# Final layer's output phase and closing layer norm of the GNN: residual add, row statistics and normalisation spread over Pool, Activation and Vector, with four PSUM banks for the output product

A Trainium2 kernel in raw Bass, reviewed for correctness before it was run.

## The reference

~~~python
import numpy as np
import jax
import jax.numpy as jnp
def _softmax(x, axis=-1):
    return jax.nn.softmax(x, axis=axis)
def _gelu(x):
    return jax.nn.gelu(x, approximate=True)
def _silu(x):
    return jax.nn.silu(x)
def _sigmoid(x):
    return jax.nn.sigmoid(x)
def _layernorm(x, axis=-1, eps=1e-05):
    m = jnp.mean(x, axis=axis, keepdims=True)
    v = jnp.var(x, axis=axis, keepdims=True)
    return (x - m) / jnp.sqrt(v + eps)
def _scatter_add(tgt, idx, src, axis=0):
    return tgt.at[idx].add(src)
def _segment_sum(src, seg, n):
    return jax.ops.segment_sum(src, seg, n)
kernel_name = 'mk_gnn_resnorm_d1_gnn_r8_9a40d8'
def setup_inputs(seed: int=0):
    np.random.seed(seed)
    _w = jnp.asarray
    def _rec_inputs():
        import jax
        import jax.numpy as jnp
        _gk = jax.random.key(seed)
        x = -0.0004942 + 1 * jax.random.normal(jax.random.fold_in(_gk, 1), (6250, 128), jnp.float32)
        src = jax.random.randint(jax.random.fold_in(_gk, 2), (100000,), 0, 6250, jnp.int32)
        dst = jax.random.randint(jax.random.fold_in(_gk, 3), (100000,), 0, 6250, jnp.int32)
        _o = jnp.argsort(dst, stable=True)
        src = src[_o]
        dst = dst[_o]
        edge_type_6 = jax.random.randint(jax.random.fold_in(_gk, 12), (100000,), 0, 6, jnp.int32)
        node_type_3 = jax.random.randint(jax.random.fold_in(_gk, 13), (6250,), 0, 3, jnp.int32)
        return (x, src, dst, edge_type_6, node_type_3)
    x, src, dst, edge_type_6, node_type_3 = _rec_inputs()
    def _L0_gnn_setup():
        import jax, jax.numpy as jnp
        import numpy as np
        N, E, D_IN, H, HD = (3750, 30000, 128, 4, 32)
        NT, ET, L = (3, 6, 5)
        D = H * HD
        def typed_linear(x, types, W):
            out = jnp.zeros((x.shape[0], W.shape[-1]), x.dtype)
            for t in range(W.shape[0]):
                out = out + jnp.where((types == t)[:, None], x @ W[t], jnp.float32(0.0))
            return out
        def typed_linear_heads(xe, types, W):
            out = jnp.zeros(xe.shape, xe.dtype)
            for t in range(W.shape[1]):
                yt = jnp.einsum('ehd,hdo->eho', xe, W[:, t])
                out = out + jnp.where((types == t)[:, None, None], yt, jnp.float32(0.0))
            return out
        def hgt_conv(x, src, dst, ntype, etype, Wk, Wq, Wv, Wa, pri, att, msg, skip):
            n = x.shape[0]
            k = typed_linear(x, ntype, Wk).reshape(n, H, HD)
            q = typed_linear(x, ntype, Wq).reshape(n, H, HD)
            v = typed_linear(x, ntype, Wv).reshape(n, H, HD)
            kw = typed_linear_heads(k[src], etype, att)
            a = jnp.sum(kw * q[dst], axis=-1) * pri[:, etype].T / np.float32(np.sqrt(HD))
            amax = jax.ops.segment_max(a, dst, num_segments=n)
            amax = jnp.where(jnp.isfinite(amax), amax, jnp.float32(0.0))
            ae = jnp.exp(a - amax[dst])
            w = ae / jax.ops.segment_sum(ae, dst, num_segments=n)[dst]
            m = typed_linear_heads(v[src], etype, msg) * w[:, :, None]
            h = jax.ops.segment_sum(m, dst, num_segments=n).reshape(n, D)
            h = typed_linear(h, ntype, Wa)
            alpha = jax.nn.sigmoid(skip)[ntype][:, None]
            return h * alpha + x * (jnp.float32(1.0) - alpha)
        key = jax.random.key(seed)
        ks = jax.random.split(key, 12)
        s_in = np.float32(1.0 / np.sqrt(D_IN))
        s_d = np.float32(1.0 / np.sqrt(D))
        s_hd = np.float32(1.0 / np.sqrt(HD))
        return dict(x=jax.random.normal(ks[0], (N, D_IN), jnp.float32), Wk=jax.random.normal(ks[1], (L, NT, D_IN, D), jnp.float32) * s_in, Wq=jax.random.normal(ks[2], (L, NT, D_IN, D), jnp.float32) * s_in, Wv=jax.random.normal(ks[3], (L, NT, D_IN, D), jnp.float32) * s_in, Wa=jax.random.normal(ks[4], (L, NT, D, D), jnp.float32) * s_d, rel_pri=jnp.ones((L, H, ET), jnp.float32), rel_att=jax.random.normal(ks[5], (L, H, ET, HD, HD), jnp.float32) * s_hd, rel_msg=jax.random.normal(ks[6], (L, H, ET, HD, HD), jnp.float32) * s_hd, skip=jnp.ones((L, NT), jnp.float32), src=jax.random.randint(ks[7], (E,), 0, N, jnp.int32), dst=jax.random.randint(ks[8], (E,), 0, N, jnp.int32), ntype=jax.random.randint(ks[9], (N,), 0, NT, jnp.int32), etype=jax.random.randint(ks[10], (E,), 0, ET, jnp.int32))
    _L0_gnn_all = _L0_gnn_setup()
    _L0_gnn_in = {k: v for k, v in _L0_gnn_all.items() if k in ('Wk', 'Wq', 'Wv', 'Wa', 'rel_pri', 'rel_att', 'rel_msg', 'skip')}
    del _L0_gnn_all
    return {'x': x, 'src': src, 'dst': dst, 'edge_type_6': edge_type_6, 'node_type_3': node_type_3, 'L0_gnn_Wk': _L0_gnn_in['Wk'], 'L0_gnn_Wq': _L0_gnn_in['Wq'], 'L0_gnn_Wv': _L0_gnn_in['Wv'], 'L0_gnn_Wa': _L0_gnn_in['Wa'], 'L0_gnn_rel_pri': _L0_gnn_in['rel_pri'], 'L0_gnn_rel_att': _L0_gnn_in['rel_att'], 'L0_gnn_rel_msg': _L0_gnn_in['rel_msg'], 'L0_gnn_skip': _L0_gnn_in['skip']}
def reference(x, src, dst, edge_type_6, node_type_3, L0_gnn_Wk, L0_gnn_Wq, L0_gnn_Wv, L0_gnn_Wa, L0_gnn_rel_pri, L0_gnn_rel_att, L0_gnn_rel_msg, L0_gnn_skip):
    import jax
    import jax.numpy as jnp
    def _L0_gnn_ref(x, Wk, Wq, Wv, Wa, rel_pri, rel_att, rel_msg, skip, src, dst, ntype, etype):
        import jax, jax.numpy as jnp
        import numpy as np
        N, E, D_IN, H, HD = (3750, 30000, 128, 4, 32)
        NT, ET, L = (3, 6, 5)
        D = H * HD
        def typed_linear(x, types, W):
            out = jnp.zeros((x.shape[0], W.shape[-1]), x.dtype)
            for t in range(W.shape[0]):
                out = out + jnp.where((types == t)[:, None], x @ W[t], jnp.float32(0.0))
            return out
        def typed_linear_heads(xe, types, W):
            out = jnp.zeros(xe.shape, xe.dtype)
            for t in range(W.shape[1]):
                yt = jnp.einsum('ehd,hdo->eho', xe, W[:, t])
                out = out + jnp.where((types == t)[:, None, None], yt, jnp.float32(0.0))
            return out
        def hgt_conv(x, src, dst, ntype, etype, Wk, Wq, Wv, Wa, pri, att, msg, skip):
            n = x.shape[0]
            k = typed_linear(x, ntype, Wk).reshape(n, H, HD)
            q = typed_linear(x, ntype, Wq).reshape(n, H, HD)
            v = typed_linear(x, ntype, Wv).reshape(n, H, HD)
            kw = typed_linear_heads(k[src], etype, att)
            a = jnp.sum(kw * q[dst], axis=-1) * pri[:, etype].T / np.float32(np.sqrt(HD))
            amax = jax.ops.segment_max(a, dst, num_segments=n)
            amax = jnp.where(jnp.isfinite(amax), amax, jnp.float32(0.0))
            ae = jnp.exp(a - amax[dst])
            w = ae / jax.ops.segment_sum(ae, dst, num_segments=n)[dst]
            m = typed_linear_heads(v[src], etype, msg) * w[:, :, None]
            h = jax.ops.segment_sum(m, dst, num_segments=n).reshape(n, D)
            h = typed_linear(h, ntype, Wa)
            alpha = jax.nn.sigmoid(skip)[ntype][:, None]
            return h * alpha + x * (jnp.float32(1.0) - alpha)
        h = x
        for l in range(L):
            h = hgt_conv(h, src, dst, ntype, etype, Wk[l], Wq[l], Wv[l], Wa[l], rel_pri[l], rel_att[l], rel_msg[l], skip[l])
        return h
    x = _layernorm(x + _L0_gnn_ref(x, L0_gnn_Wk, L0_gnn_Wq, L0_gnn_Wv, L0_gnn_Wa, L0_gnn_rel_pri, L0_gnn_rel_att, L0_gnn_rel_msg, L0_gnn_skip, src, dst, node_type_3, edge_type_6), axis=-1)
    return x
_drawn_inputs = setup_inputs
def setup_inputs(seed=0):
    import zlib
    import numpy as np
    out = dict(_drawn_inputs(seed))
    spreads = {'L0_gnn_rel_pri': (1.0, 0.6), 'L0_gnn_skip': (1.0, 0.6)}
    factors = {'L0_gnn_Wk': 8.0,
     'L0_gnn_Wq': 8.0,
     'L0_gnn_Wv': 8.0,
     'L0_gnn_Wa': 8.0,
     'L0_gnn_rel_att': 8.0,
     'L0_gnn_rel_msg': 8.0}
    for name, (base, spread) in spreads.items():
        noise = np.random.default_rng([zlib.crc32(name.encode()), seed]).standard_normal(out[name].shape)
        drawn = base * np.exp(spread * noise) if base else spread * noise
        out[name] = jnp.asarray(drawn.astype(out[name].dtype))
    for name, factor in factors.items():
        out[name] = (out[name] * factor).astype(out[name].dtype)
    return out
~~~

## The kernel before

This version passed the check below.

Parts that the change does not touch are left out, as marked.

~~~python
from contextlib import ExitStack
import concourse.bass as bass
from concourse import mybir
F32 = mybir.dt.float32
BF16 = mybir.dt.bfloat16
I32 = mybir.dt.int32
U8 = mybir.dt.uint8
ALU = mybir.AluOpType
ACT = mybir.ActivationFunctionType
AX = mybir.AxisListType.X
P = 128
N, E, D, H, HD = 6250, 100000, 128, 4, 32
NT, ET, L = 3, 6, 5
TILES = -(-N // P)
LAST = N - (TILES - 1) * P
CHUNKS = -(-E // P)
CB = -(-CHUNKS // P)
STEPS = CHUNKS + TILES - 1
QUADS = -(-STEPS // 4)
SP_ = 4 * QUADS
GROUPS = 8
GROUP = P // GROUPS
BS, BQ = 32, 8
BLOCKS = QUADS // BQ
TURNS = BLOCKS // 2
assert BLOCKS * BQ == QUADS and BS * H == P and BS == 4 * BQ
RING = 2 * BQ
LAG = BQ + 4
ITERS = (QUADS - 2 * RING) // RING
assert QUADS == 2 * RING + ITERS * RING
TU = 8
TITERS = (TILES - 1 - 2 * TU) // TU
assert TILES == 2 * TU + TITERS * TU + 1
ROW = 2 * D
AW = D + H
BIG = 1.5e38
NO_DST = 30000.0
EPS = 1e-5
R4 = D // 32
def gnn(nc, x, src, dst, etype, ntype, Wk, Wq, Wv, Wa, pri, att, msg, skip, out):
    table = nc.dram_tensor("table", (TILES * P * ET, ROW), F32, kind="Internal").ap()
    table_bytes = table.rearrange("(o n) c -> o (n c)", o=1).bitcast(U8)
    table_tiles = table.rearrange("(t p e) c -> t p (e c)", p=P, e=ET)
    with ExitStack() as ctx:
        def sb(name, shape, dt=F32):
            return ctx.enter_context(nc.sbuf_tensor(name, shape, dt))
        def sem(name):
            return ctx.enter_context(nc.semaphore(name))
        ps = ctx.enter_context(nc.psum_tensor("ps", [P, 8, 512], F32))
# ... lines 50 to 109 left out
        fade = sb("fade", [P, H])
        flat = rows[:].rearrange("p a b c -> p (a b c)")
        off = [0]
        def carve(*shape):
            n = 1
            for v in shape:
                n *= v
            v = flat[:, off[0]:off[0] + n]
            off[0] += n
            assert off[0] <= RING * 4 * ROW
            return v
        tab = carve(2, ET * ROW).rearrange("p (b e c) -> p b e c", b=2, e=ET)
        kvT = carve(2, 2 * D).rearrange("p (b t c) -> p b t c", b=2, t=2)
        staged = carve(2, D).rearrange("p (b c) -> p b c", b=2)
        staged_h = carve(2, D).rearrange("p (b c) -> p b c", b=2)
        aggT = carve(2, D).rearrange("p (b c) -> p b c", b=2)
        rden = carve(TILES, H).rearrange("p (t c) -> p t c", c=H)
        share = carve(TILES, NT).rearrange("p (t c) -> p t c", c=NT)
        off[0] = RING * 4 * ROW - TILES * P - 2 * NT * D
        FREE_SLOTS = off[0] // (4 * ROW)
        hmT = carve(2, NT * D).rearrange("p (b t c) -> p b t c", b=2, t=NT)
        type_row = carve(TILES, P)
        hT = acc[:, :, 0:D]
        s_load = sem("graph_loaded")
        s_x = sem("x_loaded")
        s_pool0 = sem("constants_ready")
        s_pre = sem("prepare_dve")
        s_prepe = sem("prepare_pe")
        s_w = sem("weights_loaded")
        s_wa = sem("wa_loaded")
        s_phase = sem("phase_ends")
# ... lines 141 to 161 left out
        s_hn = sem("denominators_ready")
        s_g = sem("wa_product")
        s_h = sem("h_updated")
        s_irow = sem("index_row_loaded")
        s_row = [sem(f"rows_staged{g}") for g in range(GROUPS)]
# ... lines 167 to 171 left out
        s_ohT = sem("onehot_copied")
        s_qe = sem("q_expanded")
        s_dot = sem("dots_done")
        s_wm = sem("weighted_ready")
        s_ohf = sem("onehot32_ready")
        s_agg = sem("summed")
        s_add = sem("accumulated")
        s_smp = sem("softmax_products")
        s_smd = sem("softmax_dve")
        s_sme = sem("exp_done")
        s_act = sem("gates_and_roots")
        s_out = sem("out_stored")
        def positions(eng, body):
            for k in range(RING):
                body(k, k, 0, k // BQ)
            with eng.Fori(0, ITERS) as it:
                for k in range(RING):
                    body(it * RING + (RING + k), k, it + 1, it * 2 + (2 + k // BQ))
            for q in range(QUADS - RING, QUADS + LAG + 1):
                body(q, q % RING, q // RING, q // BQ)
        def tiles(eng, body):
            for k in range(TU):
                body(k, k % 2, k // 2)
            with eng.Fori(0, TITERS) as it:
                for k in range(TU):
                    body(it * TU + (TU + k), k % 2, it * (TU // 2) + (TU + k) // 2)
            for k in range(TILES - TU - 1, TILES):
                body(k, k % 2, k // 2)
        def stores_before(l, b, pair):
            return (l * (TILES - TILES // 2 if b == 0 else TILES // 2) + pair) * 16
        def at(i, n=1):
            return bass.ds(i, n)
        def tiles_of(q, engine):
            _, ts = nc.values_load_multi_w_load_instructions(
                tile_of[0:1, at(4 * q, 4)], engines=[engine], min_val=0, max_val=TILES - 1,
                skip_runtime_bounds_check_because="a step's tile counts the tiles 1..TILES-1 that began before it")
            return ts
        def is_first(v, n=1):
            return isinstance(v, int) and v < n
        def beyond(v, total=QUADS):
            return isinstance(v, int) and v >= total
        def summed(q):
            a = q - LAG
            return None if is_first(a, 0) or beyond(a) else a
        def piece(slot, n):
            k = slot % BQ
            return (None, None) if k > 3 or is_first(n) or beyond(n - 1, BLOCKS) else (k, n - 1)
        def is_last(v, total):
            return isinstance(v, int) and v == total - 1
        def hold(eng, semaphore, value):
            eng.wait_ge(semaphore, value)
            eng.sem_inc(s_held, 1)
        def end_phase(eng, number):
            eng.drain().then_inc(s_phase, 1)
            hold(eng, s_phase, 5 * number)
        PER = 2
        def number(l, k):
            return 1 + l * PER + k
        def layers(eng, edges_, output_, project_, between_, last=None):
            end_phase(eng, 1)
            project_(0)
            def one(l, after):
# ... lines 234 to 243 left out
        SM = 4
# ... lines 245 to 260 left out
        def _(sp):
# ... lines 262 to 283 left out
            sp.dma_start(h[:, 0:TILES - 1, :], x[0:(TILES - 1) * P, :].rearrange("(t p) c -> p t c", p=P)
                         ).then_inc(s_x, 16)
            sp.dma_start(h[0:LAST, TILES - 1, :], x[(TILES - 1) * P:N, :]).then_inc(s_x, 16)
            sp.wait_ge(s_x, 32)
            def weights(l):
                for w, d in ((wk, Wk), (wq, Wq), (wv, Wv)):
# ... lines 290 to 292 left out
                for hh in range(H):
                    a, b = HD * hh, HD * hh + HD
                    for w, d in ((attw, att), (msgw, msg)):
                        sp.dma_start(w[a:b, :, :],
                                     d[at(l), hh, :, :, :].rearrange("l t i o -> (l i) t o")).then_inc(s_w, 16)
                sp.dma_start(priw[:], pri[at(l), :, :].broadcast_to((P, H, ET))).then_inc(s_w, 16)
            WN = 16 * (3 * R4 + 2 * H + 1)
            def wa_load(l):
# ... lines 301 to 324 left out
            def to_ring(l, turn):
                for g in range(GROUPS):
                    hold(sp, s_row[g], l * (TURNS * 16 * GROUP) + turn * (16 * GROUP) + 16 * GROUP)
                hold(sp, s_wm, l * QUADS + turn * RING + 1)
                sp.dma_start(rows[:, RING - 1, 3, :], stage[:]).then_inc(s_side, 16)
            def ring_filled(l, turn):
                hold(sp, s_side, l * (TURNS * 16) + turn * 16 + 16)
            def edges_(l):
                index_row(0)
                gather_rows(l, 0)
                with sp.Fori(0, TURNS - 1) as turn:
                    to_ring(l, turn)
                    index_row(turn + 1)
                    ring_filled(l, turn)
                    gather_rows(l, turn + 1)
                to_ring(l, TURNS - 1)
                ring_filled(l, TURNS - 1)
                wa_load(l)
                if not isinstance(l, int):
                    hold(sp, s_qn, l * TILES + TILES)
                    weights(l + 1)
                    hold(sp, s_w, l * WN + 2 * WN)
                hold(sp, s_wa, l * (16 * R4) + 16 * R4)
            def output_(l):
                return
            def project_(l):
                types_load()
                def body(t, b, pair):
                    hold(sp, s_tabk, l * TILES + t + 1)
                    hold(sp, s_tabv, l * TILES + t + 1)
                    sp.dma_start(table_tiles[at(t), :, :].rearrange("t p c -> (t p) c"),
                                 tab[:, b].rearrange("p e c -> p (e c)")).then_inc(s_tabst[b], 16)
                tiles(sp, body)
                for b in range(2):
                    n = TILES - TILES // 2 if b == 0 else TILES // 2
                    hold(sp, s_tabst[b], l * (n * 16) + n * 16)
            def between_(l):
                project_(l + 1)
            sp.wait_ge(s_pool0, 3)
            weights(0)
            sp.wait_ge(s_w, WN)
            def last():
                xin = flat[:, 0:TILES * D].rearrange("p (t c) -> p t c", t=TILES)
                sp.dma_start(xin[:, 0:TILES - 1, :],
                             x[0:(TILES - 1) * P, :].rearrange("(t p) c -> p t c", p=P)).then_inc(s_x, 16)
                sp.dma_start(xin[0:LAST, TILES - 1, :], x[(TILES - 1) * P:N, :]).then_inc(s_x, 16)
                sp.wait_ge(s_h, L * TILES + 1)
                sp.dma_start(out[0:(TILES - 1) * P, :].rearrange("(t p) c -> p t c", p=P),
                             h[:, 0:TILES - 1, :]).then_inc(s_out, 16)
                sp.dma_start(out[(TILES - 1) * P:N, :], h[0:LAST, TILES - 1, :]).then_inc(s_out, 16)
                sp.wait_ge(s_out, 32)
            layers(sp, edges_, output_, project_, between_, last)
        @block.gpsimd
        def _(pool):
            pool.memset(raw_dst[:, (CB - 1) * P:CB * P].bitcast(I32),
                        int(NO_DST)).then_inc(s_pool0, 1)
            pool.memset(raw_src[:, (CB - 1) * P:CB * P].bitcast(I32), 0)
            pool.memset(flat[:, (CB - 1) * P:CB * P].bitcast(I32), 0)
            pool.memset(h[:, TILES - 1, :], 0.0)
            pool.memset(oh[:].rearrange("p a b c -> p (a b c)").bitcast(I32)[:, TILES - 1:TILES], 0)
            pool.drain().then_inc(s_pool0, 2)
            pool.memset(ones[:], 1.0)
            pool.memset(zeros[:], 0.0)
# ... lines 388 to 395 left out
            pool.drain().then_inc(s_pool0, 1)
            def edges_(l):
                def body(q, slot, use, n):
                    if beyond(q):
                        return
                    if not is_first(q, RING):
                        hold(pool, s_wm, l * QUADS + q - (RING - 1))
                    half = slot // BQ
                    if isinstance(q, int) and q == FREE_SLOTS:
                        hold(pool, s_qn, l * TILES + TILES)
                    if slot % BQ == 0 and not is_first(q, RING):
                        hold(pool, s_idx, l * (BLOCKS - 2) + n - 1)
                    for j in range(3 if slot == RING - 1 else 4):
                        c = 4 * (slot % BQ) + j
                        pool.indirect_dma_start(
# ... lines 411 to 414 left out
            def stage_sum(l, t, b):
                pool.tensor_tensor(staged[:, b, :].rearrange("p (r h c) -> p h c r", r=R4, h=H),
                                   acc[:, at(t), 0:D].rearrange("p a (h c r) -> p (a h) c r", h=H, r=R4),
                                   rden[:, at(t), :].rearrange("p a (h c r) -> p (a h) c r", c=1, r=1
                                                               ).broadcast_to((P, H, HD // R4, R4)), ALU.mult)
                pool.drain().then_inc(s_am, 1)
            def stage_h(t, b):
                pool.tensor_copy(staged_h[:, b, :].rearrange("p (r i) -> p r i", r=R4),
                                 h[:, at(t), :].rearrange("p a (i r) -> p r (a i)", r=R4))
                pool.drain().then_inc(s_hm, 1)
            def first_indices():
                pool.tensor_copy(idx_now[:], idx[:, 0:2 * BS].rearrange("p (a c) -> p a c", a=2))
            def output_(l):
                hold(pool, s_hn, l + 1)
                def body(t, b, pair):
                    if not is_first(t, 2):
                        hold(pool, s_atr, l * TILES + t - 1)
                    stage_sum(l, t, b)
                tiles(pool, body)
            def project_(l):
                def body(t, b, pair):
                    if not is_first(t, 2):
                        hold(pool, s_tr, l * TILES + t - 1)
                    stage_h(t, b)
                tiles(pool, body)
                first_indices()
            def between_(l):
                n = (l + 1) * TILES
                hold(pool, s_hn, l + 1)
                def body(t, b, pair):
                    if is_first(t):
                        stage_sum(l, 0, 0)
                        stage_sum(l, 1, 1)
                    if not beyond(t + 2, TILES):
                        hold(pool, s_atr, l * TILES + t + 1)
                        stage_sum(l, t + 2, b)
                    hold(pool, s_h, l * TILES + t + 1)
                    if not is_first(t, 2):
                        hold(pool, s_tr, n + t - 1)
                    stage_h(t, b)
                tiles(pool, body)
                first_indices()
            layers(pool, edges_, output_, project_, between_)
        @block.tensor
        def _(pe):
            cnt = prod[:, 0, 0:TILES]
            pe.wait_ge(s_pre, 1)
            pe.matmul(ps[0:TILES - 1, 0, 0:1], cnt[:, 1:TILES], ones[:, 0:1], start=True,
                      stop=True).then_inc(s_prepe, 1)
            pe.wait_ge(s_pre, 2)
            below = wmsg[:].rearrange("p a b c -> p (a b c)")[0:TILES - 1, 0:SP_]
            for k in range(2):
                last = pe.matmul(ps[:, k, 0:SP_ // 2], ones[0:TILES - 1, :],
                                 below[:, k * (SP_ // 2):(k + 1) * (SP_ // 2)], start=True, stop=True)
            last.then_inc(s_prepe, 1)
            pe.wait_ge(s_pre, 3)
            for a, (arr, _) in enumerate(prep_arrays()):
                for k in range(2):
                    for kb in range(CB):
# ... lines 474 to 483 left out
            last.then_inc(s_prepe, 1)
            for a, v in enumerate((acc_, qn)):
                pe.wait_ge(s_pre, 5 + a)
                v = v[:].rearrange("p t c -> p (t c)")
                for n in range(BLOCKS):
                    pe.transpose(psf[:, n * P:(n + 1) * P], v[:, n * P:(n + 1) * P], ident[:])
                if a == 0:
# ... lines 491 to 494 left out
            def turn_sum(t, b, bank):
                pe.transpose(ps[:, bank, 0:P], staged[:, b, :], ident[:]).then_inc(s_atr, 1)
            def wa_product(t, b, bank):
                pe.matmul(ps[:, bank, 0:NT * D], aggT[:, b, :], wa[:].rearrange("p t c -> p (t c)"),
                          start=True, stop=True).then_inc(s_g, 1)
            def kv(t, b, bank):
                for a, w in enumerate((wk, wv)):
# ... lines 502 to 516 left out
            def products(l, t, b):
# ... lines 518 to 527 left out
                last.then_inc(s_tabp, 1)
            def project_(l):
                def go(t, b):
                    if not is_first(t, 2):
# ... lines 532 to 534 left out
                def body(t, b, pair):
                    if is_first(t):
                        go(0, 0)
                    if not is_last(t, TILES):
                        go(t + 1, 1 - b)
                    pe.wait_ge(s_hmT, l * TILES + t + 1)
                    if not is_first(t, 2):
                        pe.wait_ge(s_kvT, l * TILES + t - 1)
                    kv(t, b, 2 + b)
                    if not is_first(t):
                        products(l, t - 1, 1 - b)
                    if is_last(t, TILES):
                        products(l, t, b)
                tiles(pe, body)
            def output_(l):
                def go(t, b):
                    if not is_first(t, 2):
                        pe.wait_ge(s_aT, l * TILES + t - 1)
                    pe.wait_ge(s_am, l * TILES + t + 1)
                    turn_sum(t, b, b)
                def body(t, b, pair):
                    if is_first(t):
                        go(0, 0)
                    if not is_last(t, TILES):
                        go(t + 1, 1 - b)
                    pe.wait_ge(s_aT, l * TILES + t + 1)
                    if not is_first(t, 2):
                        pe.wait_ge(s_h, l * TILES + t - 1)
                    wa_product(t, b, 2 + b)
                tiles(pe, body)
            def between_(l):
                n = (l + 1) * TILES
                def sums(t, b):
                    pe.wait_ge(s_am, l * TILES + t + 1)
                    if not is_first(t):
                        pe.wait_ge(s_aT, l * TILES + t)
                    turn_sum(t, b, 1)
                def out_product(t, b):
                    pe.wait_ge(s_aT, l * TILES + t + 1)
                    if not is_first(t):
                        pe.wait_ge(s_h, l * TILES + t)
                    wa_product(t, b, 0)
                def projections(t, b):
                    pe.wait_ge(s_hmT, n + t + 1)
# ... lines 579 to 581 left out
                def body(t, b, pair):
# ... lines 583 to 586 left out
                    if not beyond(t + 2, TILES):
                        sums(t + 2, b)
                    if not is_last(t, TILES):
                        out_product(t + 1, 1 - b)
                    pe.wait_ge(s_hm, n + t + 1)
# ... lines 592 to 602 left out
                tiles(pe, body)
            def edges_(l):
                def turn_onehot(q, b, pair):
                    pe.wait_ge(s_oh[b], l * (QUADS // 2) + pair + 1)
# ... lines 607 to 674 left out
        def _(act):
# ... lines 676 to 693 left out
            def queries(l):
                def body(t, b, pair):
                    act.wait_ge(s_qp, l * TILES + t + 1)
                    act.copy(qn[:, at(t), :].rearrange("p a c -> p (a c)"), ps[:, 6 + b, 0:D]).then_inc(s_qn, 1)
                tiles(act, body)
            def sum_copy(l, t, b, bank):
                act.wait_ge(s_atr, l * TILES + t + 1)
                if not is_first(t, 2):
                    act.wait_ge(s_g, l * TILES + t - 1)
                act.copy(aggT[:, b, :], ps[:, bank, 0:P]).then_inc(s_aT, 1)
            def project_(l):
                def body(t, b, pair):
                    if is_first(t):
                        h_copy(l, 0, 0)
                    if not is_last(t, TILES):
                        h_copy(l, t + 1, 1 - b)
                    kv_copy(l, t, b, 2 + b)
                    if not is_first(t):
                        v_half(l, t - 1, 1 - b, pair - 1 + b)
                    if is_last(t, TILES):
                        v_half(l, t, b, pair)
                tiles(act, body)
            def output_(l):
                def body(t, b, pair):
                    sum_copy(l, t, b, b)
                tiles(act, body)
            def between_(l):
                def body(t, b, pair):
                    if is_first(t):
                        sum_copy(l, 0, 0, 1)
                        sum_copy(l, 1, 1, 1)
                    if not beyond(t + 2, TILES):
                        sum_copy(l, t + 2, b, 1)
                    h_copy(l + 1, t, 3)
                    if not is_first(t):
                        kv_copy(l + 1, t - 1, 1 - b, 2)
                    if not is_first(t, 2):
                        v_half(l + 1, t - 2, b, pair - 1)
                    if is_last(t, TILES):
                        kv_copy(l + 1, t, b, 2)
                        v_half(l + 1, t - 1, 1 - b, pair - 1 + b)
                        v_half(l + 1, t, b, pair)
                tiles(act, body)
            def edges_(l):
                squares = prod[:, 1, :].bitcast(BF16).rearrange("p (u c) -> p u c", u=2)
                def onehot(out_, q, b, turn, used=None):
                    if isinstance(q, int):
                        act.drain()
                    for j in range(4):
                        act.activation(squares[:, turn % 2, j * P:(j + 1) * P], iota_n[:], ACT.Square,
                                       bias=dloc[:, at(4 * q + j)], scale=-1.0)
                    act.drain()
                    if used is not None:
                        act.wait_ge(s_agg, used)
                    return act.activation(out_[:, b].rearrange("p s c -> p (s c)"), squares[:, turn % 2, :],
                                          ACT.Relu, bias=ones[:, 0:1], scale=-1.0)
                def body(q, slot, use, n):
                    b = slot % 2
# ... lines 752 to 761 left out
                    if k == 3:
                        act.wait_ge(s_smd, l * (SM * BLOCKS) + SM * m + 3)
                        act.activation(fade4[:, 1, :], fade4[:, 0, :], ACT.Exp)
                        act.activation(aT[:], aT[:], ACT.Exp).then_inc(s_sme, 1)
                    if b == 0 and not beyond(q + 2):
                        onehot(oh, q + 2, b, turn).then_inc(s_oh[b], 1)
                    a = summed(q + 1)
                    if a is not None:
                        onehot(ohf, a, 1 - b, turn + 1 + b, None if is_first(a, 2) else l * QUADS + a - 1).then_inc(s_ohf, 1)
                queries(l)
                positions(act, body)
            act.wait_ge(s_load, 16 * 12)
            act.activation(beta[:, :, 0:NT], alpha[:, :, 0:NT], ACT.Exp, scale=-1.0).then_inc(s_act, 1)
            def last():
                act.wait_ge(s_smd, L * SM * BLOCKS + 1)
                act.activation(prod[:, 0, 0:TILES], prod[:, 1, 0:TILES], ACT.Sqrt).then_inc(s_act, 1)
            layers(act, edges_, output_, project_, between_, last)
        @block.vector
        def _(dve):
            f2 = "p a b c -> p (a b c)"
            half = SP_ // 2
            dve.wait_ge(s_pool0, 4)
            dve.tensor_scalar(ident[:], iota_n[:], iota_p[:], None, ALU.is_equal)
            dve.tensor_scalar(identb[:], iota_n[:], iota_p[:], None, ALU.is_equal)
            for e, lane in enumerate((0, P - 1)):
                dve.tensor_scalar(pick[:, e, :], iota_p[:].broadcast_to((P, 4)), float(lane), None, ALU.is_equal)
            dve.wait_ge(s_load, 16 * 12)
            (dstf, _), (idxf, _) = prep_arrays()
            dve.tensor_copy(dstf, raw_dst.bitcast(I32).rearrange("p (k c) -> p k c", k=CB))
            dve.scalar_tensor_tensor(
                out=idxf, in0=raw_src.bitcast(I32).rearrange("p (k c) -> p k c", k=CB),
                scalar=float(ET), in1=flat[:, 0:CB * P].bitcast(I32).rearrange("p (k c) -> p k c", k=CB),
                op0=ALU.mult, op1=ALU.add)
            dve.drain()
            scratch = wmsg[:].rearrange(f2)[:, 0:CB * P]
            for t in range(1, TILES):
                dve.tensor_scalar(scratch.rearrange("p (k c) -> p k c", k=CB), dstf, float(P * t), None,
                                  ALU.is_lt, ALU.add, accum_out=prod[:, 0, t:t + 1])
                if t < TILES - 1:
                    dve.drain()
            dve.drain().then_inc(s_pre, 1)
            T1 = TILES - 1
            whole = prod[0:T1, 1, 0:1].bitcast(I32)
            rank = prod[0:T1, 1, 1:2]
            dve.wait_ge(s_prepe, 1)
            dve.tensor_copy(whole, ps[0:T1, 0, 0:1])
# ... lines 808 to 865 left out
            NB = BLOCKS * P
# ... lines 867 to 955 left out
            def shares(l):
                dve.tensor_scalar(rden, acc[:, :, D:AW], 0.5, None, ALU.max)
                dve.tensor_tensor(share, tmask[:], alpha[:, at(l), :].rearrange("p a (t c) -> p (a t) c", c=1
                                                                                ).broadcast_to((P, TILES, NT)),
                                  ALU.mult)
                dve.drain()
                dve.reciprocal(rden, rden)
                dve.drain().then_inc(s_hn, 1)
            def mixed(l, t, bank):
                hrow = h[:, at(t), :].rearrange("p a c -> p (a c)")
                dve.wait_ge(s_g, l * TILES + t + 1)
                for t3 in range(NT):
                    last = dve.scalar_tensor_tensor(out=hrow, in0=ps[:, bank, t3 * D:(t3 + 1) * D],
                                                    scalar=share[:, at(t), t3:t3 + 1].rearrange("p a b -> p (a b)"),
                                                    in1=hrow, op0=ALU.mult, op1=ALU.add)
                    if t3 < NT - 1:
                        dve.drain()
                last.then_inc(s_h, 1)
            def project_(l):
                types_ready(l)
                def body(t, b, pair):
                    if is_first(t):
                        masked(l, 0, 0)
                    if not is_last(t, TILES):
                        masked(l, t + 1, 1 - b)
                    if not is_first(t):
                        k_half(l, t - 1, 1 - b, pair - 1 + b)
                    if is_last(t, TILES):
                        k_half(l, t, b, pair)
                tiles(dve, body)
            def output_(l):
                shares(l)
                def body(t, b, pair):
                    mixed(l, t, 2 + b)
                tiles(dve, body)
            def between_(l):
                shares(l)
                types_ready(l + 1)
                def body(t, b, pair):
                    if is_first(t):
                        mixed(l, 0, 0)
                    if not is_last(t, TILES):
                        mixed(l, t + 1, 0)
                    masked(l + 1, t, b)
                    if not is_first(t, 2):
                        k_half(l + 1, t - 2, b, pair - 1)
                    if is_last(t, TILES):
                        k_half(l + 1, t - 1, 1 - b, pair - 1 + b)
                        k_half(l + 1, t, b, pair)
                tiles(dve, body)
            def edges_(l):
                def onehot(q, b):
                    for j in range(4):
                        last = dve.tensor_scalar(oh[:, b, j, :], iota_nb[:], dloc[:, at(4 * q + j)], None,
                                                 ALU.is_equal)
                    return last
                def softmax_piece(k, n, par):
                    g = l * (SM * BLOCKS) + SM * n
                    def maxima():
                        dve.tensor_tensor_scan(mT[:], seg_now[:, 0:P], mT[:], -BIG, ALU.min, ALU.max)
                        dve.drain()
                        dve.tensor_tensor_scan(mT[:, ::-1], seg_now[:, 1:P + 1][:, ::-1], mT[:, ::-1], -BIG,
                                               ALU.min, ALU.max)
                        dve.drain()
                    dve.wait_ge(s_smp, g + (k + 1))
# ... lines 1021 to 1059 left out
                    if k == 3:
                        dve.tensor_copy(weight[:, par, :], ps[:, 1, P:2 * P])
                        dve.scalar_tensor_tensor(
                            out=fade[:], in0=ps[:, 1, 2 * P:2 * P + H],
                            scalar=meets[:, 0, at(n)], in1=meets[:, 1, at(n)].broadcast_to((P, H)),
                            op0=ALU.mult, op1=ALU.add)
                    dve.drain().then_inc(s_smd, 1)
                def body(q, slot, use, n):
                    b = slot % 2
# ... lines 1069 to 1096 left out
                    if not beyond(q):
# ... lines 1098 to 1103 left out
                        dve.tensor_tensor(prod[:, 0, :].rearrange("p (s c) -> p s c", s=4),
                                          ps[:, 2 + b, :].rearrange("p (s c) -> p s c", s=4),
                                          rows[:, slot, :, 0:D], ALU.mult)
                    if c is not None:
                        dve.wait_ge(s_agg, l * QUADS + c + 1)
                    add_window(0)
                    dve.drain()
                    if not beyond(q):
                        dve.tensor_reduce(score[:, slot // BQ, (slot % BQ) * 4 * H:(slot % BQ + 1) * 4 * H
                                                ].rearrange("p (s h) -> p s h", h=H),
                                          prod[:, 0, :].rearrange("p (s h c) -> p s h c", s=4, h=H),
                                          AX, ALU.add).then_inc(s_dot, 1)
                    add_window(1)
                    if c is None:
                        dve.drain()
                    else:
                        dve.drain().then_inc(s_add, 1)
                    if a is not None and aslot % BQ == 0 and not is_first(a):
                        t0 = tiles_of(a, mybir.EngineType.DVE)[0]
                        msgs = acc[:, at(t0), 0:D].rearrange("p a (h c) -> p (a h) c", h=H)
                        exps = acc[:, at(t0), D:AW].rearrange("p a h -> p (a h)")
                        dve.tensor_tensor(msgs, msgs, fade[:].rearrange("p (h c) -> p h c", c=1
                                                                       ).broadcast_to((P, H, HD)), ALU.mult)
                        dve.tensor_tensor(exps, exps, fade[:], ALU.mult)
                        dve.drain()
                    k, m = piece(slot, n)
                    if k is not None:
                        softmax_piece(k, m, 1 - slot // BQ)
                    if slot % BQ == 6:
                        keep_part(l, n)
                queries(l)
                positions(dve, body)
            def last():
                xin = flat[:, 0:TILES * D].rearrange("p (t c) -> p t c", t=TILES)
                stat = prod[:, 1, 0:TILES]
                bc = stat.rearrange("p (t c) -> p t c", c=1).broadcast_to((P, TILES, D))
                dve.wait_ge(s_x, 64)
                dve.tensor_tensor(h[:, 0:TILES - 1, :], h[:, 0:TILES - 1, :], xin[:, 0:TILES - 1, :], ALU.add)
                dve.tensor_tensor(h[0:LAST, TILES - 1, :], h[0:LAST, TILES - 1, :], xin[0:LAST, TILES - 1, :], ALU.add)
                dve.drain()
                dve.tensor_reduce(stat, h[:], AX, ALU.add)
                dve.drain()
                dve.tensor_scalar(stat, stat, 1.0 / D, None, ALU.mult)
                dve.drain()
                dve.tensor_tensor(h[:], h[:], bc, ALU.subtract)
                dve.drain()
                dve.tensor_tensor(acc[:, :, 0:D], h[:], h[:], ALU.mult)
                dve.drain()
                dve.tensor_reduce(stat, acc[:, :, 0:D], AX, ALU.add)
                dve.drain()
                dve.tensor_scalar(stat, stat, 1.0 / D, EPS, ALU.mult, ALU.add)
                dve.drain().then_inc(s_smd, 1)
                dve.wait_ge(s_act, 2)
                dve.reciprocal(stat, prod[:, 0, 0:TILES])
                dve.drain()
                dve.tensor_tensor(h[:], h[:], bc, ALU.mult)
                dve.drain().then_inc(s_h, 1)
            layers(dve, edges_, output_, project_, between_, last)
_INS = ['x', 'src', 'dst', 'edge_type_6', 'node_type_3', 'L0_gnn_Wk', 'L0_gnn_Wq', 'L0_gnn_Wv', 'L0_gnn_Wa',
        'L0_gnn_rel_pri', 'L0_gnn_rel_att', 'L0_gnn_rel_msg', 'L0_gnn_skip']
def kernel(**inputs):
    import numpy as _np
    import concourse.bacc as _bacc
    from concourse import mybir as _mybir
    from concourse.bass_utils import run_bass_kernel_spmd as _run
    nc = _bacc.Bacc("TRN2", target_bir_lowering=False, num_devices=1)
    arrays, args = {}, []
    for name in _INS:
        a = _np.ascontiguousarray(inputs[name])
        arrays[f"in_{name}"] = a
        args.append(nc.dram_tensor(f"in_{name}", a.shape, _mybir.dt.from_np(a.dtype), kind="ExternalInput").ap())
    args.append(nc.dram_tensor("out_0", (N, D), _mybir.dt.float32, kind="ExternalOutput").ap())
    gnn(nc, *args)
    r = _run(nc, [arrays], core_ids=[0])
    return r.results[0]["out_0"]
~~~

## The change

The tail of the kernel is shortened by moving the residual load and add, the row means and the squared deviations into the last layer's output phase, tile by tile. SP loads x into `xin`, Pool adds it to `h`, PE cycles the Wa product through four banks, and Vector interleaves the three type contributions of neighbouring tiles so that one drain serves three. Activation takes minus the mean and the sum of squared deviations through its accumulator as tiles finish. What remains for `last` is the root and reciprocal, one fused add-multiply per tile split between Vector and Pool, and six stores issued as pieces become ready.

~~~diff
--- before.py
+++ after.py
@@ -124,8 +124,12 @@
         staged_h = carve(2, D).rearrange("p (b c) -> p b c", b=2)
         aggT = carve(2, D).rearrange("p (b c) -> p b c", b=2)
         rden = carve(TILES, H).rearrange("p (t c) -> p t c", c=H)
         share = carve(TILES, NT).rearrange("p (t c) -> p t c", c=NT)
+        xin = carve(TILES, D).rearrange("p (t c) -> p t c", t=TILES)
+        minus_mean = carve(TILES)
+        squares_sum = carve(TILES)
+        unused = carve(2, D).rearrange("p (b c) -> p b c", b=2)
         off[0] = RING * 4 * ROW - TILES * P - 2 * NT * D
         FREE_SLOTS = off[0] // (4 * ROW)
         hmT = carve(2, NT * D).rearrange("p (b t c) -> p b t c", b=2, t=NT)
         type_row = carve(TILES, P)
@@ -180,8 +184,14 @@
         s_smd = sem("softmax_dve")
         s_sme = sem("exp_done")
         s_act = sem("gates_and_roots")
         s_out = sem("out_stored")
+        s_xin = sem("residual_loaded")
+        s_hx = sem("residual_added")
+        s_stat = sem("sums_of_rows_done")
+        s_var = sem("variances_ready")
+        s_norm_d = sem("tiles_normalised_by_dve")
+        s_norm_p = sem("tiles_normalised_by_pool")
         def positions(eng, body):
             for k in range(RING):
                 body(k, k, 0, k // BQ)
             with eng.Fori(0, ITERS) as it:
@@ -196,8 +206,21 @@
                 for k in range(TU):
                     body(it * TU + (TU + k), k % 2, it * (TU // 2) + (TU + k) // 2)
             for k in range(TILES - TU - 1, TILES):
                 body(k, k % 2, k // 2)
+        def tiles4(eng, body):
+            for k in range(TU):
+                body(k, k % 4)
+            with eng.Fori(0, TITERS) as it:
+                for k in range(TU):
+                    body(it * TU + (TU + k), k % 4)
+            for k in range(TILES - TU - 1, TILES):
+                body(k, k % 4)
+        by_dve = ((0, 11), (11, 22), (22, 33))
+        by_pool = ((33, 41), (41, TILES))
+        def normalise(eng, t):
+            return eng.tensor_scalar(h[:, t, :], h[:, t, :], minus_mean[:, t:t + 1], squares_sum[:, t:t + 1],
+                                     ALU.add, ALU.mult)
         def stores_before(l, b, pair):
             return (l * (TILES - TILES // 2 if b == 0 else TILES // 2) + pair) * 16
         def at(i, n=1):
             return bass.ds(i, n)
@@ -345,9 +368,11 @@
                     weights(l + 1)
                     hold(sp, s_w, l * WN + 2 * WN)
                 hold(sp, s_wa, l * (16 * R4) + 16 * R4)
             def output_(l):
-                return
+                sp.dma_start(xin[:, 0:TILES - 1, :],
+                             x[0:(TILES - 1) * P, :].rearrange("(t p) c -> p t c", p=P)).then_inc(s_xin, 16)
+                sp.dma_start(xin[0:LAST, TILES - 1, :], x[(TILES - 1) * P:N, :]).then_inc(s_xin, 16)
             def project_(l):
                 types_load()
                 def body(t, b, pair):
                     hold(sp, s_tabk, l * TILES + t + 1)
@@ -363,17 +388,19 @@
             sp.wait_ge(s_pool0, 3)
             weights(0)
             sp.wait_ge(s_w, WN)
             def last():
-                xin = flat[:, 0:TILES * D].rearrange("p (t c) -> p t c", t=TILES)
-                sp.dma_start(xin[:, 0:TILES - 1, :],
-                             x[0:(TILES - 1) * P, :].rearrange("(t p) c -> p t c", p=P)).then_inc(s_x, 16)
-                sp.dma_start(xin[0:LAST, TILES - 1, :], x[(TILES - 1) * P:N, :]).then_inc(s_x, 16)
-                sp.wait_ge(s_h, L * TILES + 1)
-                sp.dma_start(out[0:(TILES - 1) * P, :].rearrange("(t p) c -> p t c", p=P),
-                             h[:, 0:TILES - 1, :]).then_inc(s_out, 16)
+                def store(a, b):
+                    sp.dma_start(out[a * P:b * P, :].rearrange("(t p) c -> p t c", p=P), h[:, a:b, :]
+                                 ).then_inc(s_out, 16)
+                for i, (a, b) in enumerate(by_dve):
+                    sp.wait_ge(s_norm_d, i + 1)
+                    store(a, b)
+                    if i < 2:
+                        sp.wait_ge(s_norm_p, i + 1)
+                        store(by_pool[i][0], min(by_pool[i][1], TILES - 1))
                 sp.dma_start(out[(TILES - 1) * P:N, :], h[0:LAST, TILES - 1, :]).then_inc(s_out, 16)
-                sp.wait_ge(s_out, 32)
+                sp.wait_ge(s_out, 16 * 6)
             layers(sp, edges_, output_, project_, between_, last)
         @block.gpsimd
         def _(pool):
             pool.memset(raw_dst[:, (CB - 1) * P:CB * P].bitcast(I32),
@@ -429,9 +456,20 @@
                 def body(t, b, pair):
                     if not is_first(t, 2):
                         hold(pool, s_atr, l * TILES + t - 1)
                     stage_sum(l, t, b)
+                    if is_first(t):
+                        hold(pool, s_xin, 32)
+                    p = LAST if is_last(t, TILES) else P
+                    pool.tensor_tensor(h[0:p, at(t), :], h[0:p, at(t), :], xin[0:p, at(t), :], ALU.add)
+                    pool.drain().then_inc(s_hx, 1)
                 tiles(pool, body)
+            def last():
+                pool.wait_ge(s_var, 2)
+                for a, b in by_pool:
+                    for t in range(a, b):
+                        normalise(pool, t)
+                    pool.drain().then_inc(s_norm_p, 1)
             def project_(l):
                 def body(t, b, pair):
                     if not is_first(t, 2):
                         hold(pool, s_tr, l * TILES + t - 1)
@@ -453,9 +491,9 @@
                         hold(pool, s_tr, n + t - 1)
                     stage_h(t, b)
                 tiles(pool, body)
                 first_indices()
-            layers(pool, edges_, output_, project_, between_)
+            layers(pool, edges_, output_, project_, between_, last)
         @block.tensor
         def _(pe):
             cnt = prod[:, 0, 0:TILES]
             pe.wait_ge(s_pre, 1)
@@ -551,18 +589,19 @@
                     if not is_first(t, 2):
                         pe.wait_ge(s_aT, l * TILES + t - 1)
                     pe.wait_ge(s_am, l * TILES + t + 1)
                     turn_sum(t, b, b)
-                def body(t, b, pair):
+                def body(t, place):
+                    b = place % 2
                     if is_first(t):
                         go(0, 0)
                     if not is_last(t, TILES):
                         go(t + 1, 1 - b)
                     pe.wait_ge(s_aT, l * TILES + t + 1)
-                    if not is_first(t, 2):
-                        pe.wait_ge(s_h, l * TILES + t - 1)
-                    wa_product(t, b, 2 + b)
-                tiles(pe, body)
+                    if not is_first(t, 4):
+                        pe.wait_ge(s_h, l * TILES + t - 3)
+                    wa_product(t, b, 2 + place)
+                tiles4(pe, body)
             def between_(l):
                 n = (l + 1) * TILES
                 def sums(t, b):
                     pe.wait_ge(s_am, l * TILES + t + 1)
@@ -713,11 +752,30 @@
                     if is_last(t, TILES):
                         v_half(l, t, b, pair)
                 tiles(act, body)
             def output_(l):
+                def mean(t, b):
+                    act.wait_ge(s_h, l * TILES + t + 1)
+                    act.activation(unused[:, b, :], h[:, at(t), :].rearrange("p a c -> p (a c)"), ACT.Copy,
+                                   scale=-1.0 / D, accum_out=minus_mean[:, at(t)])
+                def spread(t, b):
+                    act.activation(unused[:, b, :], h[:, at(t), :].rearrange("p a c -> p (a c)"), ACT.Square,
+                                   bias=minus_mean[:, at(t)], accum_out=squares_sum[:, at(t)])
                 def body(t, b, pair):
                     sum_copy(l, t, b, b)
+                    if not is_first(t, 4):
+                        mean(t - 4, 0)
+                    if not is_first(t, 5):
+                        spread(t - 5, 1)
+                    if not is_first(t, 4):
+                        act.drain()
                 tiles(act, body)
+                for t in range(TILES, TILES + 5):
+                    if t - 4 < TILES:
+                        mean(t - 4, 0)
+                    spread(t - 5, 1)
+                    act.drain()
+                act.sem_inc(s_stat, 1)
             def between_(l):
                 def body(t, b, pair):
                     if is_first(t):
                         sum_copy(l, 0, 0, 1)
@@ -772,9 +830,9 @@
                 positions(act, body)
             act.wait_ge(s_load, 16 * 12)
             act.activation(beta[:, :, 0:NT], alpha[:, :, 0:NT], ACT.Exp, scale=-1.0).then_inc(s_act, 1)
             def last():
-                act.wait_ge(s_smd, L * SM * BLOCKS + 1)
+                act.wait_ge(s_var, 1)
                 act.activation(prod[:, 0, 0:TILES], prod[:, 1, 0:TILES], ACT.Sqrt).then_inc(s_act, 1)
             layers(act, edges_, output_, project_, between_, last)
         @block.vector
         def _(dve):
@@ -984,11 +1042,27 @@
                         k_half(l, t, b, pair)
                 tiles(dve, body)
             def output_(l):
                 shares(l)
-                def body(t, b, pair):
-                    mixed(l, t, 2 + b)
-                tiles(dve, body)
+                def mix(t, place, t3):
+                    hrow = h[:, at(t), :].rearrange("p a c -> p (a c)")
+                    return dve.scalar_tensor_tensor(out=hrow, in0=ps[:, 2 + place % 4, t3 * D:(t3 + 1) * D],
+                                                    scalar=share[:, at(t), t3:t3 + 1].rearrange("p a b -> p (a b)"),
+                                                    in1=hrow, op0=ALU.mult, op1=ALU.add)
+                def body(t, place):
+                    if not is_first(t, 2):
+                        mix(t - 2, place - 2, 2).then_inc(s_h, 1)
+                    if not is_first(t):
+                        mix(t - 1, place - 1, 1)
+                    dve.wait_ge(s_g, l * TILES + t + 1)
+                    dve.wait_ge(s_hx, t + 1)
+                    mix(t, place, 0)
+                    dve.drain()
+                tiles4(dve, body)
+                mix(TILES - 2, TILES - 2, 2).then_inc(s_h, 1)
+                mix(TILES - 1, TILES - 1, 1)
+                dve.drain()
+                mix(TILES - 1, TILES - 1, 2).then_inc(s_h, 1)
             def between_(l):
                 shares(l)
                 types_ready(l + 1)
                 def body(t, b, pair):
@@ -1133,32 +1207,19 @@
                         keep_part(l, n)
                 queries(l)
                 positions(dve, body)
             def last():
-                xin = flat[:, 0:TILES * D].rearrange("p (t c) -> p t c", t=TILES)
                 stat = prod[:, 1, 0:TILES]
-                bc = stat.rearrange("p (t c) -> p t c", c=1).broadcast_to((P, TILES, D))
-                dve.wait_ge(s_x, 64)
-                dve.tensor_tensor(h[:, 0:TILES - 1, :], h[:, 0:TILES - 1, :], xin[:, 0:TILES - 1, :], ALU.add)
-                dve.tensor_tensor(h[0:LAST, TILES - 1, :], h[0:LAST, TILES - 1, :], xin[0:LAST, TILES - 1, :], ALU.add)
-                dve.drain()
-                dve.tensor_reduce(stat, h[:], AX, ALU.add)
-                dve.drain()
-                dve.tensor_scalar(stat, stat, 1.0 / D, None, ALU.mult)
-                dve.drain()
-                dve.tensor_tensor(h[:], h[:], bc, ALU.subtract)
-                dve.drain()
-                dve.tensor_tensor(acc[:, :, 0:D], h[:], h[:], ALU.mult)
-                dve.drain()
-                dve.tensor_reduce(stat, acc[:, :, 0:D], AX, ALU.add)
-                dve.drain()
-                dve.tensor_scalar(stat, stat, 1.0 / D, EPS, ALU.mult, ALU.add)
-                dve.drain().then_inc(s_smd, 1)
+                dve.wait_ge(s_stat, 1)
+                dve.tensor_scalar(stat, squares_sum, 1.0 / D, EPS, ALU.mult, ALU.add)
+                dve.drain().then_inc(s_var, 1)
                 dve.wait_ge(s_act, 2)
-                dve.reciprocal(stat, prod[:, 0, 0:TILES])
-                dve.drain()
-                dve.tensor_tensor(h[:], h[:], bc, ALU.mult)
-                dve.drain().then_inc(s_h, 1)
+                dve.reciprocal(squares_sum, prod[:, 0, 0:TILES])
+                dve.drain().then_inc(s_var, 1)
+                for a, b in by_dve:
+                    for t in range(a, b):
+                        normalise(dve, t)
+                    dve.drain().then_inc(s_norm_d, 1)
             layers(dve, edges_, output_, project_, between_, last)
 _INS = ['x', 'src', 'dst', 'edge_type_6', 'node_type_3', 'L0_gnn_Wk', 'L0_gnn_Wq', 'L0_gnn_Wv', 'L0_gnn_Wa',
         'L0_gnn_rel_pri', 'L0_gnn_rel_att', 'L0_gnn_rel_msg', 'L0_gnn_skip']
 def kernel(**inputs):
~~~

## The check

The check is the build for the chip, then a run in the instruction-level simulator with its race detector on. The run must end, and the outputs must be finite and agree with the reference within bounds. The ways it can end:

A. it passes
B. a data race: two accesses to the same memory (SBUF, PSUM or DRAM) that nothing orders, a PSUM bank conflict among them
C. a semaphore race: a wait that different increments can meet, or an increment or clear that is not ordered with a wait and can change what the wait sees
D. deadlock or hang: instructions wait on each other for ever, whether the build finds the cycle, the simulator stops, or the run times out
E. NaN or inf turns up in an output or on the way
F. wrong values: finite, but they differ from the reference by more than the check allows
G. a read of memory that was never written or still holds another tile's data, or an access out of bounds
H. the build refuses the kernel: no space, an operand or instruction that the hardware rules do not allow, or a check of the builder such as low-precision accumulation
I. the chip stops the program with an error

## The review, before the run

Constants: TILES = 49, LAST = 106, TU = 8, TITERS = 4. `tiles4` covers 0–7, 8–39 and 40–48. Its place is always t % 4, because TU and 40 are multiples of 4.

**Space.** The carve reaches 4695 after `share`. `xin` takes 4695–10967, `minus_mean` ends at 11016, `squares_sum` at 11065 and `unused` at 11321, below 16384. `off[0]` is then reset to 9344, so `FREE_SLOTS` stays 9. `xin` and the statistics overlap `hmT` and `type_row`. Those serve projections and the queries early in the edge phase, not the final output phase. Ring slots also lie there, but the phase barrier after `edges_` orders them.

**Barrier before `last`.** Its lines are omitted. The old SP `last` overwrote `staged`, `rden` and `share` with no wait of its own and passed, so a barrier must exist. The new `s_stat` and `s_var` waits cover the new data anyway.

**Residual.** Two DMAs add 32 to `s_xin`, and Pool waits for the full 32. The last tile uses `p = LAST`, so unloaded rows are not read. `pool.drain().then_inc(s_hx, 1)` meets `dve.wait_ge(s_hx, t + 1)`; `s_hx` is used in one layer only. Adding x early is correct because `mixed` already accumulates into `h` directly, so the skip scaling precedes this phase.

**PSUM.** PE writes bank 2 + t % 4 after `s_h >= l*49 + t - 3`, so tile t-4 has finished. Vector reads tiles t-2, t-1 and t, in three other banks than tile t+1. Python's modulo maps `place - 2 = -2` to 2. The tail's 47 and 48 map to banks 5 and 2, matching PE. Transposes keep banks 0 and 1 under `s_aT`. This respects the bank-collision rule in the Trainium skill's PSUM page.

**Vector chain.** The three updates of one `h` row fall in bodies t, t+1 and t+2, with a drain after each. `s_h` rises 47 times in bodies and twice in the tail, in tile order, giving 49.

**Deadlock.** PE at t needs tile t-4. That is closed by the first instruction of Vector body t-2, which needs products only through t-3. Activation at t waits for the same tile after issuing copy t. Pool is at most held by transposes already possible. No cycle forms.

**Statistics.** `mean(t-5)` and `spread(t-5)` are separated by the previous body's drain. The same drain orders reuse of both `unused` halves. The tail trips 49–53 finish means 45–48 and spreads 44–48. The bias is minus the mean, so the Square sum is two-pass variance times D. Every column is written once before use.

**Last.** `s_var` reaches 1 for Activation and 2 for Pool. `s_act` is 1 from beta plus 1 from Sqrt. The reciprocal overwrites `squares_sum` after a drained read. `normalise` computes (h - mean) * rstd. Vector covers 0–33 and Pool 33–49, with no overlap. `s_norm_d` reaches 3 and `s_norm_p` reaches 2. The stores are five plus the partial tile, so 96 is right. The partial tile follows `s_norm_p >= 2`, waited at i = 1. Waiting for the whole total suits the DMA page's warning about shared semaphores.

**Numerics.** The addition order changes. Squares were already taken in fp32, and padded rows stay finite through EPS.

**Least trust.** `accum_out=minus_mean[:, at(t)]` on `ACT.Copy` has a register-held offset. Apart from `spread`'s `accum_out=squares_sum[:, at(t)]`, accumulator outputs elsewhere in the visible code are static and on Vector. Register offsets already occur in Activation biases and outputs. If the accumulator carried over between instructions the values would be wrong. Second is Pool's `tensor_scalar` with two pointer scalars, a form not seen before in the visible code.

A 84%, B 4%, C 1%, D 2%, E 1%, F 3%, G 1%, H 4%, I 0%

Forecast: A

## The result

The version passed the check. It also gave the right result on a Trainium2 chip.

## Which parts matter

Each of these was run through the same check:

- the change without its part at lines 776 to 1160 (from `act.wait_ge(s_smd, L * SM * BLOCKS + 1)`) of the kernel before: failed with a data race ("PsumBankConflict: PSUM bank conflict (core 0): PE WRITE(ps) and the earlier DVE READ(ps) both use PSUM bank 2, partitions 0-31, and nothing orders them: the earlier instruction is DVE instruction #14512 and engine PE is only synchronized with DVE instructions through #14507. Two engines may not access one 2048-byte PSUM bank within the same 32-partition quadrant at the same time, reads included and whether or not their bytes overlap (here partitions 0-127 on DVE and 0-127 on PE): the bank is one single-ported RAM per partition and the hardware does not a")

## Why

**PSUM banks.** PE writes tile t's product with `wa_product(t, b, 2 + place)`. Vector reads it with `in0=ps[:, 2 + place % 4, t3 * D:(t3 + 1) * D]`. `tiles4` passes k % 4 as the place on both engines. TU = 8 and the tail's start 40 are multiples of 4, so the place is t % 4 throughout. Calls such as `mix(t - 2, place - 2, 2)` stay right because the index is reduced modulo 4.

PE's guard `pe.wait_ge(s_h, l * TILES + t - 3)` asks for tiles 0 to t-4, and tile t-4 is the last user of that bank.

The run without lines 776 to 1160 decides this place. It restored Vector's old `mixed(l, t, 2 + b)`, which reads banks 2 and 3 only, while PE kept four banks and the looser wait. At t = 4 PE would write bank 2 after tile 0, yet the old Vector code reads tile 2 from bank 2, and no wait covers that read. The report names that kind of pair: PE write, earlier DVE read, bank 2. Its instruction numbers are not tied to a tile here. So the looser wait is legal only together with the matching bank index on Vector.

**Order of updates to one row of `h`.** Tile t gets its three contributions in Vector bodies t, t+1 and t+2, and each body ends in `dve.drain()`. The tail has its own drain between `mix(TILES - 1, TILES - 1, 1)` and `mix(TILES - 1, TILES - 1, 2)`. Without that drain the last update could read a row not yet written. Not run.

**Residual add.** Pool's `pool.drain().then_inc(s_hx, 1)` meets `dve.wait_ge(s_hx, t + 1)` before Vector's first touch of the row. For tiles 0 to 47 Vector's `s_g` wait already implies it, because PE waits for `s_am` of tile t+1 before product t, and Pool raises that after its drained add of tile t. For tile 48 nothing else shown orders the two, so dropping the wait would leave Pool and Vector writing that tile unordered. The run above dropped it too, but reported only the bank conflict, so it does not test this separately. `p = LAST if is_last(t, TILES) else P` keeps Pool off rows of `xin` that neither residual DMA filled. Not run.

**Progress.** PE's product t comes after its own wait for tile t-4. Vector signals that tile at the start of body t-2, having needed products only through t-3. Activation issues `sum_copy(l, t, b, b)` before `mean(t - 4, 0)`, so copy t is not behind that wait. Copy t+1 is behind it, but the wait needs products through t-3 and no further. Putting the mean at tile t instead would make Activation wait for tile t, whose `s_h` comes two Vector bodies later and needs copies Activation has not issued. Not run.

**Statistics.** `mean(t - 4, 0)` and `spread(t - 5, 1)` in one body concern different tiles. The previous body's `act.drain()` lies between a tile's mean and its use as bias. Trips 49 to 53 finish means 45 to 48 and spreads 44 to 48.

**Closing counts.** `s_act` reaches 2 from beta and the root. `s_var` reaches 2, which Pool waits for. The stores are five plus the partial tile, matching `sp.wait_ge(s_out, 16 * 6)`. The pieces 0–33 and 33–49 do not overlap.

**What is not settled.** Any barrier before `last` lies in the omitted lines and is inferred, not seen. The one partial run removed three pieces of code together: Activation's closing wait, Vector's output phase and Vector's closing phase. It speaks for the bank pairing only.

## On a chip

This version also gave the right result on a Trainium2 chip, which is the shown evidence for the accumulator outputs and the drains as used here. One such result does not rule out a rare timing fault. A phase barrier in the omitted lines, if one stands before `last`, would order the sums before Vector's `last` as well, since `end_phase` puts its increment on the drain.

## The review in hindsight

The forecast was right. The deciding step was the PSUM paragraph, which compared PE's "bank 2 + t % 4 after `s_h >= l*49 + t - 3`" with the banks Vector still reads, and checked the negative place and the tail's banks 5 and 2. The run with Vector's part left out failed exactly where that pairing breaks. The deadlock paragraph's chain, through the first instruction of Vector body t-2, also stands up to counting.

One line was passed over. The statistics paragraph never examined `act.sem_inc(s_stat, 1)`, a bare increment after a drain and the signal that Vector's `last` waits on for the sums. The barrier paragraph took the wait on it as sufficient. It did no harm here, but it deserved a sentence beside the register-held accumulator column, which the review named as least trusted and which held.

## What to carry to other kernels

When a PSUM rotation is deepened from two banks to four, check three things together: the writer's bank index, the reader's bank index and the distance in the writer's wait. Here the writer's new index and looser wait with the reader's old index gave a bank conflict, as the run without the reader's part showed. Check that the place index stays aligned where an unrolled head, a loop and a tail meet, and that offsets such as `place - 2` are reduced modulo the number of banks.
